# Per-gather completion semaphores and paced issue for the embedding-row gathers

A Trainium2 kernel in raw Bass, reviewed for correctness before it was run.

## The reference

~~~python
import numpy as np
import jax
import jax.numpy as jnp
def _softmax(x, axis=-1):
    return jax.nn.softmax(x, axis=axis)
def _gelu(x):
    return jax.nn.gelu(x, approximate=True)
def _silu(x):
    return jax.nn.silu(x)
def _sigmoid(x):
    return jax.nn.sigmoid(x)
def _layernorm(x, axis=-1, eps=1e-05):
    m = jnp.mean(x, axis=axis, keepdims=True)
    v = jnp.var(x, axis=axis, keepdims=True)
    return (x - m) / jnp.sqrt(v + eps)
def _scatter_add(tgt, idx, src, axis=0):
    return tgt.at[idx].add(src)
def _segment_sum(src, seg, n):
    return jax.ops.segment_sum(src, seg, n)
kernel_name = 'mk_dlrm_tower_d1_rec_r8_5bc315'
def setup_inputs(seed: int=0):
    np.random.seed(seed)
    _w = jnp.asarray
    def _rec_inputs():
        import jax
        import jax.numpy as jnp
        _tk = jax.random.key(seed)
        ids = jnp.stack([jax.random.randint(jax.random.fold_in(_tk, 200 + f), (512,), 0, v, jnp.int32) for f, v in enumerate([12500, 1000, 1250, 12500, 125000, 1250, 12500, 12500, 1250, 1000, 1000, 1000, 1250, 1250, 1250, 1000, 1250, 12500, 1250, 1250, 1250, 1000, 1000, 1250, 1250, 1000])], axis=1)
        tbl_0 = 0.05 * jax.random.normal(jax.random.fold_in(_tk, 500 + 0), (12500, 128), jnp.float32)
        tbl_1 = 0.05 * jax.random.normal(jax.random.fold_in(_tk, 500 + 1), (1000, 128), jnp.float32)
        tbl_2 = 0.05 * jax.random.normal(jax.random.fold_in(_tk, 500 + 2), (1250, 128), jnp.float32)
        tbl_3 = 0.05 * jax.random.normal(jax.random.fold_in(_tk, 500 + 3), (12500, 128), jnp.float32)
        tbl_4 = 0.05 * jax.random.normal(jax.random.fold_in(_tk, 500 + 4), (125000, 128), jnp.float32)
        tbl_5 = 0.05 * jax.random.normal(jax.random.fold_in(_tk, 500 + 5), (1250, 128), jnp.float32)
        tbl_6 = 0.05 * jax.random.normal(jax.random.fold_in(_tk, 500 + 6), (12500, 128), jnp.float32)
        tbl_7 = 0.05 * jax.random.normal(jax.random.fold_in(_tk, 500 + 7), (12500, 128), jnp.float32)
        tbl_8 = 0.05 * jax.random.normal(jax.random.fold_in(_tk, 500 + 8), (1250, 128), jnp.float32)
        tbl_9 = 0.05 * jax.random.normal(jax.random.fold_in(_tk, 500 + 9), (1000, 128), jnp.float32)
        tbl_10 = 0.05 * jax.random.normal(jax.random.fold_in(_tk, 500 + 10), (1000, 128), jnp.float32)
        tbl_11 = 0.05 * jax.random.normal(jax.random.fold_in(_tk, 500 + 11), (1000, 128), jnp.float32)
        tbl_12 = 0.05 * jax.random.normal(jax.random.fold_in(_tk, 500 + 12), (1250, 128), jnp.float32)
        tbl_13 = 0.05 * jax.random.normal(jax.random.fold_in(_tk, 500 + 13), (1250, 128), jnp.float32)
        tbl_14 = 0.05 * jax.random.normal(jax.random.fold_in(_tk, 500 + 14), (1250, 128), jnp.float32)
        tbl_15 = 0.05 * jax.random.normal(jax.random.fold_in(_tk, 500 + 15), (1000, 128), jnp.float32)
        tbl_16 = 0.05 * jax.random.normal(jax.random.fold_in(_tk, 500 + 16), (1250, 128), jnp.float32)
        tbl_17 = 0.05 * jax.random.normal(jax.random.fold_in(_tk, 500 + 17), (12500, 128), jnp.float32)
        tbl_18 = 0.05 * jax.random.normal(jax.random.fold_in(_tk, 500 + 18), (1250, 128), jnp.float32)
        tbl_19 = 0.05 * jax.random.normal(jax.random.fold_in(_tk, 500 + 19), (1250, 128), jnp.float32)
        tbl_20 = 0.05 * jax.random.normal(jax.random.fold_in(_tk, 500 + 20), (1250, 128), jnp.float32)
        tbl_21 = 0.05 * jax.random.normal(jax.random.fold_in(_tk, 500 + 21), (1000, 128), jnp.float32)
        tbl_22 = 0.05 * jax.random.normal(jax.random.fold_in(_tk, 500 + 22), (1000, 128), jnp.float32)
        tbl_23 = 0.05 * jax.random.normal(jax.random.fold_in(_tk, 500 + 23), (1250, 128), jnp.float32)
        tbl_24 = 0.05 * jax.random.normal(jax.random.fold_in(_tk, 500 + 24), (1250, 128), jnp.float32)
        tbl_25 = 0.05 * jax.random.normal(jax.random.fold_in(_tk, 500 + 25), (1000, 128), jnp.float32)
        _rk = jax.random.fold_in(_tk, 7)
        r_dense_features = -0.000520686 + 1.00062 * jax.random.normal(jax.random.fold_in(_rk, 101), (512, 128), jnp.float32)
        W_top1 = 0.0405887 * jax.random.normal(jax.random.fold_in(_tk, 801), (607, 512), jnp.float32)
        W_top2 = 0.0441942 * jax.random.normal(jax.random.fold_in(_tk, 802), (512, 256), jnp.float32)
        W_top3 = 0.0625 * jax.random.normal(jax.random.fold_in(_tk, 803), (256, 1), jnp.float32)
        b_top1 = jnp.zeros((512,), jnp.float32)
        b_top2 = jnp.zeros((256,), jnp.float32)
        return (r_dense_features, ids, tbl_0, tbl_1, tbl_2, tbl_3, tbl_4, tbl_5, tbl_6, tbl_7, tbl_8, tbl_9, tbl_10, tbl_11, tbl_12, tbl_13, tbl_14, tbl_15, tbl_16, tbl_17, tbl_18, tbl_19, tbl_20, tbl_21, tbl_22, tbl_23, tbl_24, tbl_25, W_top1, b_top1, W_top2, b_top2, W_top3)
    r_dense_features, ids, tbl_0, tbl_1, tbl_2, tbl_3, tbl_4, tbl_5, tbl_6, tbl_7, tbl_8, tbl_9, tbl_10, tbl_11, tbl_12, tbl_13, tbl_14, tbl_15, tbl_16, tbl_17, tbl_18, tbl_19, tbl_20, tbl_21, tbl_22, tbl_23, tbl_24, tbl_25, W_top1, b_top1, W_top2, b_top2, W_top3 = _rec_inputs()
    def _L0_rec_setup():
        import jax, jax.numpy as jnp
        import numpy as np
        NUM_SPARSE = 26
        EMBED_DIM = 128
        BATCH = 2048
        key = jax.random.key(seed)
        k1, k2 = jax.random.split(key)
        dense_features = jax.random.normal(k1, (BATCH, EMBED_DIM), dtype=jnp.float32)
        sparse_features = jax.random.normal(k2, (BATCH, NUM_SPARSE, EMBED_DIM), dtype=jnp.float32)
        return {'dense_features': dense_features, 'sparse_features': sparse_features}
    _L0_rec_all = _L0_rec_setup()
    _L0_rec_in = {k: v for k, v in _L0_rec_all.items() if k in ()}
    del _L0_rec_all
    return {'r_dense_features': r_dense_features, 'ids': ids, 'tbl_0': tbl_0, 'tbl_1': tbl_1, 'tbl_2': tbl_2, 'tbl_3': tbl_3, 'tbl_4': tbl_4, 'tbl_5': tbl_5, 'tbl_6': tbl_6, 'tbl_7': tbl_7, 'tbl_8': tbl_8, 'tbl_9': tbl_9, 'tbl_10': tbl_10, 'tbl_11': tbl_11, 'tbl_12': tbl_12, 'tbl_13': tbl_13, 'tbl_14': tbl_14, 'tbl_15': tbl_15, 'tbl_16': tbl_16, 'tbl_17': tbl_17, 'tbl_18': tbl_18, 'tbl_19': tbl_19, 'tbl_20': tbl_20, 'tbl_21': tbl_21, 'tbl_22': tbl_22, 'tbl_23': tbl_23, 'tbl_24': tbl_24, 'tbl_25': tbl_25, 'W_top1': W_top1, 'b_top1': b_top1, 'W_top2': W_top2, 'b_top2': b_top2, 'W_top3': W_top3}
def reference(r_dense_features, ids, tbl_0, tbl_1, tbl_2, tbl_3, tbl_4, tbl_5, tbl_6, tbl_7, tbl_8, tbl_9, tbl_10, tbl_11, tbl_12, tbl_13, tbl_14, tbl_15, tbl_16, tbl_17, tbl_18, tbl_19, tbl_20, tbl_21, tbl_22, tbl_23, tbl_24, tbl_25, W_top1, b_top1, W_top2, b_top2, W_top3):
    import jax
    import jax.numpy as jnp
    def _L0_rec_ref(dense_features, sparse_features):
        import jax, jax.numpy as jnp
        import numpy as np
        NUM_SPARSE = 26
        EMBED_DIM = 128
        BATCH = 2048
        F = NUM_SPARSE + 1
        combined = jnp.concatenate([dense_features[:, None, :], sparse_features], axis=1)
        interactions = jnp.einsum('bfd,bgd->bfg', combined, combined)
        iu, ju = jnp.triu_indices(F, k=1)
        interactions_flat = interactions[:, iu, ju]
        return jnp.concatenate([dense_features, interactions_flat], axis=1)
    e = jnp.stack([tbl_0[ids[:, 0]], tbl_1[ids[:, 1]], tbl_2[ids[:, 2]], tbl_3[ids[:, 3]], tbl_4[ids[:, 4]], tbl_5[ids[:, 5]], tbl_6[ids[:, 6]], tbl_7[ids[:, 7]], tbl_8[ids[:, 8]], tbl_9[ids[:, 9]], tbl_10[ids[:, 10]], tbl_11[ids[:, 11]], tbl_12[ids[:, 12]], tbl_13[ids[:, 13]], tbl_14[ids[:, 14]], tbl_15[ids[:, 15]], tbl_16[ids[:, 16]], tbl_17[ids[:, 17]], tbl_18[ids[:, 18]], tbl_19[ids[:, 19]], tbl_20[ids[:, 20]], tbl_21[ids[:, 21]], tbl_22[ids[:, 22]], tbl_23[ids[:, 23]], tbl_24[ids[:, 24]], tbl_25[ids[:, 25]]], axis=1)
    z = _L0_rec_ref(r_dense_features, e)
    z = z.reshape(z.shape[0], -1)
    h = jnp.concatenate([z, r_dense_features], axis=1)
    h = jnp.maximum(h @ W_top1 + b_top1, 0.0)
    h = jnp.maximum(h @ W_top2 + b_top2, 0.0)
    y = h @ W_top3
    return y
_drawn_inputs = setup_inputs
def setup_inputs(seed=0):
    import zlib
    import numpy as np
    out = dict(_drawn_inputs(seed))
    spreads = {'b_top1': (0.0, 0.1), 'b_top2': (0.0, 0.1)}
    factors = {}
    for name, (base, spread) in spreads.items():
        noise = np.random.default_rng([zlib.crc32(name.encode()), seed]).standard_normal(out[name].shape)
        drawn = base * np.exp(spread * noise) if base else spread * noise
        out[name] = jnp.asarray(drawn.astype(out[name].dtype))
    for name, factor in factors.items():
        out[name] = (out[name] * factor).astype(out[name].dtype)
    return out
~~~

## The kernel before

This version passed the check below.

~~~python
import concourse.bass as bass
from concourse import mybir
from contextlib import ExitStack
F32 = mybir.dt.float32
F32R = mybir.dt.float32r
I32 = mybir.dt.int32
ACT = mybir.ActivationFunctionType
ALU = mybir.AluOpType
P = 128
B = 512
TILES = B // P
ROWS = [12500, 1000, 1250, 12500, 125000, 1250, 12500, 12500, 1250, 1000, 1000, 1000, 1250,
        1250, 1250, 1000, 1250, 12500, 1250, 1250, 1250, 1000, 1000, 1250, 1250, 1000]
NTAB = len(ROWS)
NF = NTAB + 1
SLOTS = 32
ONE_HOT = [1, 9, 10, 11, 2, 15, 5, 21, 22, 25]
GATHERED = [f for f in range(NTAB) if f not in ONE_HOT]
KP = P
CHUNKS = [-(-ROWS[f] // P) for f in ONE_HOT]
MAXC = max(CHUNKS)
CHUNK0 = [sum(CHUNKS[:i]) for i in range(len(ONE_HOT) + 1)]
NOH, NG = len(ONE_HOT), len(GATHERED)
SLOT_FEATURE = [0] + [f + 1 for f in GATHERED] + [f + 1 for f in ONE_HOT]
GROUPS_AHEAD = 5
UNIT = 32
NCK = B // UNIT
PER_GATHER = P // UNIT
GROUP = NG // PER_GATHER
assert GROUP * PER_GATHER == NG and NG * UNIT == B
NG_COL = NF
QUADS = P // 32
Q = P // QUADS
CHUNK_Q = 8
NCH = Q // CHUNK_Q
FLAT_W = NF - 1
FLAT = NF * FLAT_W
BAND = 14
BAND_ROWS = NF
NBAND = BAND_ROWS * BAND
KT, KR = 3, 9 * BAND
ONE_AT = NBAND - BAND
assert KT * KR == NBAND and BAND_ROWS * NF - BAND < FLAT + BAND
def band_pair(n):
    if n >= ONE_AT:
        return (NF - 1, n - ONE_AT - 1) if n > ONE_AT else None
    row, e = divmod(n, BAND)
    return divmod(NF * (row + 1) - BAND + e, FLAT_W)
HALVES, HB = 2, B // 2
H1, H2 = 512, 256
N1, N2 = H1 // P, H2 // P
K1 = KT + 1
OH_RING, IDS_RING = 8, 4
WARM_UP = 9
def pair_rows_of_w1():
    rows, seen = [], set()
    for k in range(KT):
        for pair in [band_pair(n) for n in range(k * KR, (k + 1) * KR)] + [None] * (P - KR):
            row = None
            if pair and pair[0] != pair[1]:
                i, j = sorted(SLOT_FEATURE[s] for s in pair)
                if (i, j) not in seen:
                    seen.add((i, j))
                    row = P + i * NF - i * (i + 1) // 2 + (j - i - 1)
            rows.append(row)
    assert len(seen) == NF * (NF - 1) // 2
    return rows
BIAS_ROW = ONE_AT // KR * P + ONE_AT % KR
ACT_CHUNK = [(i, c) for i in range(NOH) for c in ((4, 8) if CHUNKS[i] > 8 else (5,))]
DVE_CHUNK = [(i, c) for i in range(NOH) for c in range(CHUNKS[i]) if (i, c) not in ACT_CHUNK]
def chunks_made(chunks, i):
    return len([k for k in chunks if k[0] <= i])
PIECES = [[(0, 4), (4, CHUNKS[0])]] + [[(0, c)] for c in CHUNKS[1:]]
def pieces_split(i, c=None):
    return sum(len(p) for p in PIECES[:i]) + len([p for p in PIECES[i] if c is None or p[0] <= c])
AFTER_TABLE = {1: 0, 2: 1, 3: 2, 4: 3, 5: 4, 7: 5, 8: 6, 9: 7}
LOOK_ORDER = [("dense",)] + [("group", c) for c in AFTER_TABLE.values()]
LOOK_ORDER += [("group", 8), ("group", 9), ("turn", 0), ("group", 10), ("group", 11), ("turn", 1)]
LOOK_ORDER += [("group", 12), ("turn", 2), ("group", 13), ("group", 14), ("group", 15)]
LOOK_ORDER += [("layer2", 0, 0), ("layer2", 0, 1), ("turn", 3), ("layer3", 0)]
LOOK_ORDER += [("layer2", 1, 0), ("layer2", 1, 1), ("layer3", 1)]
LOOK = {what: n for n, what in enumerate(LOOK_ORDER)}
assert [k[1] for k in LOOK_ORDER if k[0] == "group"] == list(range(NCK))
def look_on_act(what):
    return what[0] == "layer2" or (what[0] == "group" and what[1] % 2 == 1)
LOOK_ACT = [w for w in LOOK_ORDER if look_on_act(w)]
LOOK_DVE = [w for w in LOOK_ORDER if not look_on_act(w)]
LATE_ORDER = [("table", i) for i in range(NOH)]
for _h in range(HALVES):
    LATE_ORDER += [("layer1", _h, 0), ("layer1", _h, 1)]
LATE = {what: n for n, what in enumerate(LATE_ORDER)}
def late_on_act(what):
    return what[0] == "table"
LATE_ACT = [w for w in LATE_ORDER if late_on_act(w)]
LATE_DVE = [w for w in LATE_ORDER if not late_on_act(w)]
ROWS_OUT = 3 * 32 + NF
def build(nc, dense, ids_rows, ids_bcast, gathered, padded, w1, w2, b2, w3, out):
    with ExitStack() as ctx:
        def sb(name, shape, dt=F32):
            return ctx.enter_context(nc.sbuf_tensor(name, shape, dt))
        def sem(name):
            return ctx.enter_context(nc.semaphore(name))
        idx_parts = sb("idx_parts", [P, 2, NCK * GROUP], I32)
        idx = sb("idx", [P, NCK * GROUP], I32)
        ids = sb("ids", [P, IDS_RING, B], I32)
        row0 = {c: sb(f"row_of_partition_{c}", [P, c]) for c in sorted(set(CHUNKS))}
        x_rows = sb("x_rows", [P, TILES, P])
        e_rows = sb("e_rows", [P, GROUPS_AHEAD, GROUP, P])
        table = sb("table", [P, 2, MAXC, P])
        table_hi = sb("table_hi", [P, 2, MAXC, P], F32R)
        table_lo = sb("table_lo", [P, 2, MAXC, P], F32R)
        onehot = sb("onehot", [P, OH_RING, B], F32R)
        distance = sb("distance", [P, 2, B])
        eT = sb("eT", [P, B, SLOTS])
        x_hi = sb("x_hi", [P, B], F32R)
        x_lo = sb("x_lo", [P, B], F32R)
        dots = sb("dots", [P, 2, NG_COL, Q])
        flip = sb("flip", [P, NG_COL, Q])
        flat = sb("flat", [P, NF - BAND + NF * (BAND_ROWS - 1)])
        band = sb("band", [P, 2, NBAND])
        pT_hi = sb("pT_hi", [P, KT, HB], F32R)
        pT_lo = sb("pT_lo", [P, KT, HB], F32R)
        w1_raw = sb("w1_raw", [P, K1 + 1, H1])
        w1_hi = sb("w1_hi", [P, K1, H1], F32R)
        w1_lo = table_lo[:, :, :, :].rearrange("p a c d -> p (a c d)")[:, 0:K1 * H1].rearrange(
            "p (k n) -> p k n", n=H1)
        w2_raw = sb("w2_raw", [P, N1, H2])
        w2_hi = sb("w2_hi", [P, N1, H2], F32R)
        w2_lo = onehot[:, 4:6, :].rearrange("p a (k n) -> p (a k) n", n=H2)
        w3_sb = sb("w3_sb", [P, N2])
        b2_sb = sb("b2_sb", [P, N2])
        h1_hi = onehot[:, 0:2, :].rearrange("p a (k b) -> p (a k) b", b=HB)
        h1_lo = onehot[:, 2:4, :].rearrange("p a (k b) -> p (a k) b", b=HB)
        h2 = sb("h2", [P, N2, HB])
        y = sb("y", [1, B])
        ident = sb("ident", [P, P])
        one_col = sb("one_col", [P, P])
        look = ctx.enter_context(nc.psum_tensor("look", [P, 2, B], F32))
        gram = ctx.enter_context(nc.psum_tensor("gram", [P, 2, CHUNK_Q, P], F32))
        late = ctx.enter_context(nc.psum_tensor("late", [P, 2, B], F32))
        idx_in = sem("idx_in")
        ids_in = [sem(f"ids_in{k}") for k in range(IDS_RING)]
        table0_in = [sem(f"table0_in{k}") for k in range(2)]
        table_in = [sem(f"table_in{k}") for k in range(2)]
        x_in = sem("x_in")
        w_in = sem("w_in")
        rows_in = [sem(f"rows_in{c}") for c in range(NCK)]
        idx_ready = sem("idx_ready")
        y_out = sem("y_out")
        ident_ready = sem("ident_ready")
        row0_ready = sem("row0_ready")
        pads_ready = sem("pads_ready")
        hi_ready = sem("hi_ready")
        lo_ready = sem("lo_ready")
        distance_ready = sem("distance_ready")
        dots_zero = sem("dots_zero")
        flip_ready = sem("flip_ready")
        flat_ready = sem("flat_ready")
        band_ready = sem("band_ready")
        band_one = sem("band_one")
        act_warm = sem("act_warm")
        onehot_act = sem("onehot_act")
        onehot_dve = sem("onehot_dve")
        onehot_used = sem("onehot_used")
        look_full = sem("look_full")
        look_act = sem("look_act")
        look_dve = sem("look_dve")
        x_hi_ready = sem("x_hi_ready")
        w_sum = sem("w_sum")
        w_hi = sem("w_hi")
        w_lo = sem("w_lo")
        gram_full = sem("gram_full")
        dots_act = sem("dots_act")
        dots_dve = sem("dots_dve")
        late_full = sem("late_full")
        late_act = sem("late_act")
        late_dve = sem("late_dve")
        pT_hi_ready = sem("pT_hi_ready")
        h1_hi_ready = sem("h1_hi_ready")
        block = ctx.enter_context(nc.Block())
        def wait_look_done(eng, what):
            if look_on_act(what):
                eng.wait_ge(look_act, LOOK_ACT.index(what) + 1)
            else:
                eng.wait_ge(look_dve, LOOK_DVE.index(what) + 1)
        def wait_look_full(eng, what):
            eng.wait_ge(look_full, LOOK[what] + 1)
        def wait_late_done(eng, what):
            if late_on_act(what):
                eng.wait_ge(late_act, LATE_ACT.index(what) + 1)
            else:
                eng.wait_ge(late_dve, LATE_DVE.index(what) + 1)
        def wait_late_full(eng, what):
            eng.wait_ge(late_full, LATE[what] + 1)
        def wait_onehot_free(eng, free):
            if free < 0:
                return
            k = max(a for a in range(NOH) if CHUNK0[a] <= free)
            if free == CHUNK0[k + 1] - 1:
                wait_late_full(eng, ("table", k))
            else:
                eng.wait_ge(onehot_used, free + 1 - k)
        @block.sync
        def _(sp):
            def load_table(i):
                c = CHUNKS[i]
                if i >= 2:
                    sp.wait_ge(lo_ready, pieces_split(i - 2))
                sp.dma_start(table[0:KP, i % 2, 0:c, :],
                             padded[i].rearrange("(p c) d -> p c d", c=c)).then_inc(table_in[i % 2], 16)
            def load_ids(i):
                if i >= IDS_RING:
                    sp.wait_ge(onehot_dve, chunks_made(DVE_CHUNK, i - IDS_RING))
                    sp.wait_ge(onehot_act, chunks_made(ACT_CHUNK, i - IDS_RING))
                sp.dma_start(ids[:, i % IDS_RING, :], ids_bcast[ONE_HOT[i]:ONE_HOT[i] + 1, :].to_broadcast([P, B])
                             ).then_inc(ids_in[i % IDS_RING], 16)
            load_ids(0)
            for k, (a, c) in enumerate(PIECES[0]):
                sp.dma_start(table[0:KP, 0, a:c, :], padded[0].rearrange(
                    "(p c) d -> p c d", c=CHUNKS[0])[:, a:c, :]).then_inc(table0_in[k], 16)
            load_ids(1)
            load_table(1)
            sp.dma_start(x_rows[:, :, :], dense.rearrange("(t p) d -> p t d", p=P)).then_inc(x_in, 16)
            load_ids(2)
            load_ids(3)
            for i in range(2, NOH):
                load_table(i)
                if i + 2 < NOH:
                    load_ids(i + 2)
                if i == NOH - 1:
                    sp.dma_start(w1_raw[:, :, :], w1).then_inc(w_in, 16)
                    sp.dma_start(w2_raw[:, :, :], w2).then_inc(w_in, 16)
                    sp.dma_start(b2_sb[:, :], b2).then_inc(w_in, 16)
                    sp.dma_start(w3_sb[:, :], w3).then_inc(w_in, 16)
            wait_look_done(sp, ("layer3", HALVES - 1))
            sp.dma_start(out, y[:, :]).then_inc(y_out, 16)
            sp.wait_ge(y_out, 16)
        @block.gpsimd
        def _(pool):
            for c in sorted(row0):
                pool.iota(row0[c][:, :], pattern=[[1, c]], base=0, channel_multiplier=c,
                          allow_small_or_imprecise_dtypes=True).then_inc(row0_ready, 1)
            pool.memset(one_col[:, :], 1.0).then_inc(ident_ready, 1)
            pool.wait_ge(ident_ready, 1)
            pool.affine_select(out=ident[:, :], in_=one_col[:, :], compare_op=ALU.is_equal, fill=0.0,
                               base=0, pattern=[[-1, P]], channel_multiplier=1).then_inc(ident_ready, 1)
            pool.wait_ge(idx_ready, 1)
            for c in range(NCK):
                if c >= GROUPS_AHEAD:
                    wait_look_full(pool, ("group", c - GROUPS_AHEAD))
                for k in range(GROUP):
                    n = c * GROUP + k
                    pool.indirect_dma_start(
                        out=e_rows[:, c % GROUPS_AHEAD, k, :], out_offset=None, in_=gathered[:, :],
                        in_offset=bass.IndirectOffsetOnAxis(ap=idx[:, n:n + 1], axis=0)
                    ).then_inc(rows_in[c], 16)
        eT_flat = eT[:, :, :].rearrange("d b s -> d (b s)")
        @block.tensor
        def _(pe):
            def look_bank(what):
                n = LOOK[what]
                if n >= 2:
                    wait_look_done(pe, LOOK_ORDER[n - 2])
                return look[:, n % 2, :]
            def late_bank(what):
                n = LATE[what]
                if n >= 2:
                    wait_late_done(pe, LATE_ORDER[n - 2])
                return late[:, n % 2, :]
            def turn_dense():
                pe.wait_ge(ident_ready, 2)
                pe.wait_ge(x_in, 16)
                bank = look_bank(("dense",))
                for t in range(TILES):
                    last = pe.transpose(bank[:, t * P:(t + 1) * P], x_rows[:, t, :], ident[:, :])
                last.then_inc(look_full, 1)
            def one_hot_product(i):
                bank = late_bank(("table", i))
                for c in range(CHUNKS[i]):
                    if c in [a for a, _ in PIECES[i]]:
                        pe.wait_ge(hi_ready, pieces_split(i, c))
                        pe.wait_ge(lo_ready, pieces_split(i, c))
                    if (i, c) in ACT_CHUNK:
                        pe.wait_ge(onehot_act, ACT_CHUNK.index((i, c)) + 1)
                    else:
                        pe.wait_ge(onehot_dve, DVE_CHUNK.index((i, c)) + 1)
                    hot = onehot[0:KP, (CHUNK0[i] + c) % OH_RING, :]
                    pe.matmul(bank, table_hi[0:KP, i % 2, c, :], hot, start=c == 0, stop=False)
                    last = pe.matmul(bank, table_lo[0:KP, i % 2, c, :], hot, start=False, stop=c == CHUNKS[i] - 1)
                    if c < CHUNKS[i] - 1:
                        last.then_inc(onehot_used, 1)
                last.then_inc(late_full, 1)
            def turn_group(c):
                bank = look_bank(("group", c))
                pe.wait_ge(rows_in[c], 16 * GROUP)
                for k in range(GROUP):
                    last = pe.transpose(bank[:, k * P:(k + 1) * P], e_rows[:, c % GROUPS_AHEAD, k, :], ident[:, :])
                last.then_inc(look_full, 1)
            def gram_chunk(n):
                upto = LOOK["group", n]
                if n == 0:
                    wait_late_done(pe, ("table", NOH - 1))
                    pe.wait_ge(pads_ready, 1)
                pe.wait_ge(look_act, len([w for w in LOOK_ACT if LOOK[w] <= upto]))
                pe.wait_ge(look_dve, len([w for w in LOOK_DVE if LOOK[w] <= upto]))
                if n >= 2:
                    pe.wait_ge(dots_act, n - 1)
                    pe.wait_ge(dots_dve, n - 1)
                for q in range(CHUNK_Q):
                    b = n * UNIT + q * QUADS
                    last = pe.matmul(gram[0:ROWS_OUT, n % 2, q, 0:QUADS * NG_COL],
                                     eT_flat[:, b * SLOTS:b * SLOTS + ROWS_OUT],
                                     eT[:, b:b + QUADS, 0:NG_COL], start=True, stop=True)
                last.then_inc(gram_full, 1)
            def turn_pairs(t):
                bank = look_bank(("turn", t))
                pe.wait_ge(band_ready, 2 * (t + 1))
                for k in range(KT):
                    last = pe.transpose(bank[0:KR, k * P:(k + 1) * P], band[:, t % 2, k * KR:(k + 1) * KR], ident[:, :])
                last.then_inc(look_full, 1)
            def layer1_out(bank, n):
                return bank[:, (n % 2) * HB:(n % 2 + 1) * HB]
            def layer1_dense(h):
                if h == 0:
                    pe.wait_ge(w_hi, K1)
                    pe.wait_ge(w_lo, K1)
                cols = slice(h * HB, (h + 1) * HB)
                for i in range(2):
                    bank = late_bank(("layer1", h, i))
                    for n in (2 * i, 2 * i + 1):
                        o, rows = layer1_out(bank, n), slice(n * P, (n + 1) * P)
                        pe.matmul(o, w1_hi[:, KT, rows], x_hi[:, cols], start=n % 2 == 0, stop=False,
                                  skip_group_check=True)
                        pe.matmul(o, w1_lo[:, KT, rows], x_hi[:, cols], start=False, stop=False,
                                  skip_group_check=True)
                        pe.matmul(o, w1_hi[:, KT, rows], x_lo[:, cols], start=False, stop=False,
                                  skip_group_check=True)
            def layer1_pairs(h):
                def products(i, weights, pairs, last_of_bank):
                    bank = late[:, LATE["layer1", h, i] % 2, :]
                    for n in (2 * i, 2 * i + 1):
                        rows = slice(n * P, (n + 1) * P)
                        for k in range(KT):
                            for w in weights:
                                last = pe.matmul(layer1_out(bank, n), w[0:KR, k, rows], pairs[0:KR, k, :], start=False,
                                                 stop=last_of_bank and k == KT - 1, skip_group_check=True)
                    return last
                for i in range(2):
                    if i == 0:
                        pe.wait_ge(pT_hi_ready, 2 * (h + 1))
                    products(i, (w1_hi, w1_lo), pT_hi, False)
                    if i == 0:
                        wait_look_done(pe, ("turn", 2 * h + 1))
                    products(i, (w1_hi,), pT_lo, True).then_inc(late_full, 1)
            def layer2(h):
                if h == 0:
                    pe.wait_ge(w_hi, K1 + N1)
                    pe.wait_ge(w_lo, K1 + N1)
                banks = [look_bank(("layer2", h, n)) for n in range(N2)]
                def step(n, k):
                    o = banks[n][:, 0:HB]
                    rows = slice(n * P, (n + 1) * P)
                    pe.matmul(o, w2_hi[:, k, rows], h1_hi[:, k, :], start=k == 0, stop=False)
                    pe.matmul(o, w2_hi[:, k, rows], h1_lo[:, k, :], start=False, stop=False)
                    return pe.matmul(o, w2_lo[:, k, rows], h1_hi[:, k, :], start=False, stop=k == N1 - 1)
                wait_late_done(pe, ("layer1", h, 0))
                for n in range(N2):
                    for k in (0, 1):
                        step(n, k)
                wait_late_done(pe, ("layer1", h, 1))
                for n in range(N2):
                    for k in (2, 3):
                        last = step(n, k)
                    last.then_inc(look_full, 1)
            def layer3(h):
                bank = look_bank(("layer3", h))
                for k in range(N2):
                    wait_look_done(pe, ("layer2", h, k))
                    last = pe.matmul(bank[0:1, 0:HB], w3_sb[:, k:k + 1], h2[:, k, :], start=k == 0, stop=k == N2 - 1)
                last.then_inc(look_full, 1)
            pe.wait_ge(ident_ready, 2)
            for _ in range(WARM_UP):
                pe.matmul(gram[:, 0, 0, :], ident[:, :], ident[:, :], start=True, stop=True)
            for i in range(NOH):
                one_hot_product(i)
                if i in AFTER_TABLE:
                    turn_group(AFTER_TABLE[i])
                if i == 0:
                    turn_dense()
            gram_chunk(0)
            gram_chunk(1)
            turn_group(8)
            gram_chunk(2)
            gram_chunk(3)
            gram_chunk(4)
            gram_chunk(5)
            turn_group(9)
            gram_chunk(6)
            turn_pairs(0)
            gram_chunk(7)
            turn_group(10)
            gram_chunk(8)
            gram_chunk(9)
            turn_group(11)
            gram_chunk(10)
            turn_pairs(1)
            layer1_dense(0)
            gram_chunk(11)
            layer1_pairs(0)
            turn_group(12)
            gram_chunk(12)
            turn_pairs(2)
            turn_group(13)
            gram_chunk(13)
            layer1_dense(1)
            turn_group(14)
            gram_chunk(14)
            turn_group(15)
            gram_chunk(15)
            layer2(0)
            turn_pairs(3)
            layer3(0)
            layer1_pairs(1)
            layer2(1)
            layer3(1)
        def group_copy(eng, copy, c, done):
            what = ("group", c)
            wait_look_full(eng, what)
            copy(eT[:, c * UNIT:(c + 1) * UNIT, 1:1 + NG],
                 look[:, LOOK[what] % 2, :].rearrange("d (f b) -> d b f", f=NG)).then_inc(done, 1)
        def dots_copy(copy, t, c, j):
            n = t * NCH + c
            rows = slice(32 * j, min(32 * j + 32, ROWS_OUT))
            q0 = c * CHUNK_Q
            return copy(dots[rows, t % 2, :, q0:q0 + CHUNK_Q],
                        gram[rows, n % 2, :, j * NG_COL:(j + 1) * NG_COL].rearrange("f q g -> f g q"))
        def turned(t):
            cols = slice(t % 2 * P, (t % 2 + 1) * P)
            src = look[0:KR, LOOK["turn", t] % 2, 0:KT * P].rearrange("p (k j q) -> p k j q", k=KT, j=QUADS)
            return [src] + [x[0:KR, :, cols].rearrange("p k (q j) -> p k j q", j=QUADS) for x in (pT_hi, pT_lo)]
        def w_piece(k):
            if k < K1:
                return w1_raw[:, k, :], w1_hi[:, k, :], w1_lo[:, k, :]
            return w2_raw[:, k - K1, :], w2_hi[:, k - K1, :], w2_lo[:, k - K1, :]
        @block.scalar
        def _(act):
            def copy(dst, src):
                return act.activation(dst, src, ACT.Copy)
            def split_hi(i):
                if i >= 2:
                    wait_late_full(act, ("table", i - 2))
                for k, (a, c) in enumerate(PIECES[i]):
                    if i == 0:
                        act.wait_ge(table0_in[k], 16)
                    else:
                        act.wait_ge(table_in[i % 2], 16 * (i // 2 + i % 2))
                    copy(table_hi[0:KP, i % 2, a:c, :], table[0:KP, i % 2, a:c, :]).then_inc(hi_ready, 1)
            def one_hot(i, c):
                n = ACT_CHUNK.index((i, c))
                free = CHUNK0[i] + c - OH_RING
                act.activation(distance[0:KP, n % 2, :], ids[0:KP, i % IDS_RING, :], ACT.Abs,
                               bias=row0[CHUNKS[i]][0:KP, c:c + 1], scale=-1.0).then_inc(distance_ready, 1)
                wait_onehot_free(act, free)
                act.wait_ge(distance_ready, n + 1)
                act.activation(onehot[0:KP, (free + OH_RING) % OH_RING, :], distance[0:KP, n % 2, :], ACT.Relu,
                               bias=1.0, scale=-1.0).then_inc(onehot_act, 1)
            def table_copy(i):
                wait_late_full(act, ("table", i))
                copy(eT[:, :, 1 + NG + i], late[:, LATE["table", i] % 2, :]).then_inc(late_act, 1)
            act.dma_start(idx_parts[:, :, :], ids_rows).then_inc(idx_in, 16)
            act.wait_ge(band_one, 1)
            copy(distance[0:1, 0, 0:1], band[0:1, 0, ONE_AT:ONE_AT + 1]).then_inc(act_warm, 1)
            act.wait_ge(row0_ready, len(row0))
            split_hi(0)
            def group(c):
                group_copy(act, copy, c, look_act)
            def early_group(i):
                if i in AFTER_TABLE and look_on_act(("group", AFTER_TABLE[i])):
                    group(AFTER_TABLE[i])
            def one_hots(i):
                act.wait_ge(ids_in[i % IDS_RING], 16 * (i // IDS_RING + 1))
                for a, c in ACT_CHUNK:
                    if a == i:
                        one_hot(i, c)
            act.wait_ge(act_warm, 1)
            one_hots(0)
            for i in range(NOH):
                if i + 1 < NOH:
                    split_hi(i + 1)
                if i == 1:
                    wait_look_full(act, ("dense",))
                    bank = look[:, LOOK["dense",] % 2, :]
                    copy(eT[:, :, 0], bank)
                    copy(x_hi[:, :], bank).then_inc(x_hi_ready, 1)
                if i >= 1:
                    table_copy(i - 1)
                early_group(i - 1)
                if i + 1 < NOH:
                    one_hots(i + 1)
            table_copy(NOH - 1)
            early_group(NOH - 1)
            act.wait_ge(w_in, 16 * 4)
            act.wait_ge(w_sum, 1)
            def dots_chunk(n):
                t, c = divmod(n, NCH)
                if t >= 2 and c == 0:
                    act.wait_ge(flip_ready, t - 1)
                act.wait_ge(gram_full, n + 1)
                dots_copy(copy, t, c, 0)
                dots_copy(copy, t, c, 1).then_inc(dots_act, 1)
            def w_split(k):
                raw, hi, _ = w_piece(k)
                copy(hi, raw).then_inc(w_hi, 1)
            def turn_hi(t):
                if t == 2:
                    wait_late_full(act, ("layer1", 0, 1))
                wait_look_full(act, ("turn", t))
                src, hi, _ = turned(t)
                copy(hi, src).then_inc(pT_hi_ready, 1)
            def h1_split(h):
                if h:
                    wait_look_full(act, ("layer2", h - 1, N2 - 1))
                for i in range(2):
                    wait_late_full(act, ("layer1", h, i))
                    act.activation(h1_hi[:, 2 * i:2 * i + 2, :], late[:, LATE["layer1", h, i] % 2, :].rearrange(
                        "n (k b) -> n k b", k=2), ACT.Relu).then_inc(h1_hi_ready, 1)
            def h2_relu(h):
                if h:
                    wait_look_full(act, ("layer3", h - 1))
                for n in range(N2):
                    wait_look_full(act, ("layer2", h, n))
                    act.activation(h2[:, n, :], look[:, LOOK["layer2", h, n] % 2, 0:HB],
                                   ACT.Relu, bias=b2_sb[:, n:n + 1]).then_inc(look_act, 1)
            for n in range(6):
                dots_chunk(n)
                w_split(n)
            group(9)
            dots_chunk(6)
            w_split(6)
            turn_hi(0)
            dots_chunk(7)
            w_split(7)
            dots_chunk(8)
            dots_chunk(9)
            group(11)
            dots_chunk(10)
            turn_hi(1)
            dots_chunk(11)
            h1_split(0)
            dots_chunk(12)
            turn_hi(2)
            group(13)
            dots_chunk(13)
            dots_chunk(14)
            group(15)
            dots_chunk(15)
            h2_relu(0)
            turn_hi(3)
            h1_split(1)
            h2_relu(1)
        @block.vector
        def _(dve):
            copy = dve.tensor_copy
            def split_lo(i):
                for a, c in PIECES[i]:
                    dve.wait_ge(hi_ready, pieces_split(i, a))
                    dve.tensor_tensor(table_lo[0:KP, i % 2, a:c, :], table[0:KP, i % 2, a:c, :],
                                      table_hi[0:KP, i % 2, a:c, :].bitcast(F32), ALU.subtract
                                      ).then_inc(lo_ready, 1)
            def one_hot(i, c):
                n = CHUNK0[i] + c
                wait_onehot_free(dve, n - OH_RING)
                dve.tensor_scalar(onehot[0:KP, n % OH_RING, :], ids[0:KP, i % IDS_RING, :],
                                  row0[CHUNKS[i]][0:KP, c:c + 1], None, ALU.is_equal).then_inc(onehot_dve, 1)
            dve.memset(band[:, :, ONE_AT:ONE_AT + 1], 1.0).then_inc(band_one, 1)
            dve.memset(eT[:, :, NF:SLOTS], 0.0).then_inc(pads_ready, 1)
            dve.wait_ge(idx_in, 16)
            dve.tensor_tensor(idx[:, :], idx_parts[:, 0, :], idx_parts[:, 1, :], ALU.add).then_inc(idx_ready, 1)
            dve.wait_ge(row0_ready, len(row0))
            def group(c):
                group_copy(dve, copy, c, look_dve)
            def early_group(i):
                if i in AFTER_TABLE and not look_on_act(("group", AFTER_TABLE[i])):
                    group(AFTER_TABLE[i])
            def one_hots(i, mine):
                for c in mine:
                    one_hot(i, c)
            mine = [c for a, c in DVE_CHUNK if a == 0]
            dve.wait_ge(ids_in[0], 16)
            one_hots(0, mine[:2])
            split_lo(0)
            one_hots(0, mine[2:])
            for i in range(NOH):
                if i + 1 < NOH:
                    split_lo(i + 1)
                    dve.wait_ge(ids_in[(i + 1) % IDS_RING], 16 * ((i + 1) // IDS_RING + 1))
                    one_hots(i + 1, [c for a, c in DVE_CHUNK if a == i + 1])
                if i == 1:
                    dve.wait_ge(x_hi_ready, 1)
                    dve.tensor_tensor(x_lo[:, :], look[:, LOOK["dense",] % 2, :], x_hi[:, :].bitcast(F32),
                                      ALU.subtract).then_inc(look_dve, 1)
                if i == 2:
                    dve.memset(dots[3 * 32:, :, :, :], 0.0).then_inc(dots_zero, 1)
                early_group(i - 1)
            dve.wait_ge(w_in, 16 * 4)
            dve.tensor_tensor(w1_raw[:, KT, :], w1_raw[:, KT, :], w1_raw[:, KT + 1, :], ALU.add
                              ).then_inc(w_sum, 1)
            early_group(NOH - 1)
            def dots_chunk(n):
                t, c = divmod(n, NCH)
                if n == 0:
                    dve.wait_ge(dots_zero, 1)
                dve.wait_ge(gram_full, n + 1)
                dots_copy(copy, t, c, 2)
                dots_copy(copy, t, c, 3).then_inc(dots_dve, 1)
            def w_split(k):
                raw, hi, lo = w_piece(k)
                dve.wait_ge(w_hi, k + 1)
                dve.tensor_tensor(lo, raw, hi.bitcast(F32), ALU.subtract).then_inc(w_lo, 1)
            def flip_tile(t):
                if t >= 2:
                    wait_look_full(dve, ("turn", t - 2))
                dve.wait_ge(dots_act, (t + 1) * NCH)
                dve.wait_ge(dots_dve, (t + 1) * NCH)
                dve.transpose(flip[:, :, :], dots[:, t % 2, :, :]).then_inc(flip_ready, 1)
                dve.wait_ge(flip_ready, t + 1)
                copy(flat[:, 0:FLAT].rearrange("p (g f) -> p g f", f=FLAT_W), flip[:, :, 0:FLAT_W]).then_inc(flat_ready, 1)
                copy(band[:, t % 2, ONE_AT + 1:], flip[:, NF - 1, 0:BAND - 1]).then_inc(band_ready, 1)
                dve.wait_ge(flat_ready, t + 1)
                copy(band[:, t % 2, 0:ONE_AT].rearrange("p (g e) -> p g e", e=BAND),
                     flat[:, NF - BAND:].rearrange("p (g e) -> p g e", e=NF)[:, :, 0:BAND]).then_inc(band_ready, 1)
            def turn_lo(t):
                dve.wait_ge(pT_hi_ready, t + 1)
                src, hi, lo = turned(t)
                dve.tensor_tensor(lo, src, hi.bitcast(F32), ALU.subtract).then_inc(look_dve, 1)
            def h1_rest(h):
                for i in range(2):
                    dve.wait_ge(h1_hi_ready, 2 * h + i + 1)
                    rows = slice(2 * i, 2 * i + 2)
                    dve.scalar_tensor_tensor(out=h1_lo[:, rows, :],
                                             in0=late[:, LATE["layer1", h, i] % 2, :].rearrange(
                                                 "n (k b) -> n k b", k=2),
                                             scalar=0.0, in1=h1_hi[:, rows, :].bitcast(F32),
                                             op0=ALU.max, op1=ALU.subtract).then_inc(late_dve, 1)
            def y_copy(h):
                wait_look_full(dve, ("layer3", h))
                copy(y[0:1, h * HB:(h + 1) * HB], look[0:1, LOOK["layer3", h] % 2, 0:HB]).then_inc(look_dve, 1)
            dots_chunk(0)
            w_split(0)
            dots_chunk(1)
            w_split(1)
            group(8)
            dots_chunk(2)
            w_split(2)
            dots_chunk(3)
            w_split(3)
            flip_tile(0)
            for n in (4, 5, 6):
                dots_chunk(n)
                w_split(n)
            turn_lo(0)
            dots_chunk(7)
            w_split(7)
            flip_tile(1)
            group(10)
            dots_chunk(8)
            dots_chunk(9)
            dots_chunk(10)
            turn_lo(1)
            dots_chunk(11)
            flip_tile(2)
            h1_rest(0)
            group(12)
            dots_chunk(12)
            turn_lo(2)
            dots_chunk(13)
            group(14)
            dots_chunk(14)
            dots_chunk(15)
            flip_tile(3)
            turn_lo(3)
            y_copy(0)
            h1_rest(1)
            y_copy(1)
def kernel(**inputs):
    import numpy as np
    import concourse.bacc as bacc
    from concourse.bass_utils import run_bass_kernel_spmd
    ids = np.ascontiguousarray(inputs["ids"])
    w1 = np.ascontiguousarray(inputs["W_top1"])
    npairs = NF * (NF - 1) // 2
    w1_rows = np.zeros(((K1 + 1) * P, H1), w1.dtype)
    w1_rows[BIAS_ROW] = inputs["b_top1"]
    for n, r in enumerate(pair_rows_of_w1()):
        if r is not None:
            w1_rows[n] = w1[r]
    w1_rows[KT * P:K1 * P] = w1[0:P]
    w1_rows[K1 * P:] = w1[P + npairs:]
    bases = np.cumsum([0] + [ROWS[f] for f in GATHERED])[:NG]
    order = ids[:, GATHERED].reshape(NCK, UNIT, GROUP, PER_GATHER).transpose(3, 1, 0, 2).reshape(P, NCK * GROUP)
    starts = np.broadcast_to(bases.reshape(1, GROUP, PER_GATHER, 1), (NCK, GROUP, PER_GATHER, UNIT))
    starts = starts.transpose(2, 3, 0, 1).reshape(P, NCK * GROUP).astype(ids.dtype)
    arrays = {
        "dense": np.ascontiguousarray(inputs["r_dense_features"]),
        "ids_rows": np.ascontiguousarray(np.stack([order, starts], axis=1)),
        "ids_bcast": np.ascontiguousarray(ids.T),
        "w1": np.ascontiguousarray(w1_rows.reshape(K1 + 1, P, H1).transpose(1, 0, 2)),
        "w2": np.ascontiguousarray(np.asarray(inputs["W_top2"]).reshape(N1, P, H2).transpose(1, 0, 2)),
        "b2": np.ascontiguousarray(np.asarray(inputs["b_top2"]).reshape(N2, P).T),
        "w3": np.ascontiguousarray(np.asarray(inputs["W_top3"]).reshape(N2, P).T),
    }
    arrays["gathered"] = np.concatenate([np.asarray(inputs[f"tbl_{f}"]) for f in GATHERED], axis=0)
    for f, c in zip(ONE_HOT, CHUNKS):
        rows = np.asarray(inputs[f"tbl_{f}"])
        arrays[f"tbl_{f}"] = np.zeros((P * c, P), rows.dtype)
        arrays[f"tbl_{f}"][:ROWS[f]] = rows
    nc = bacc.Bacc("TRN2", target_bir_lowering=False, num_devices=1)
    ap = {name: nc.dram_tensor(f"in_{name}", a.shape, mybir.dt.from_np(a.dtype), kind="ExternalInput").ap()
          for name, a in arrays.items()}
    out = nc.dram_tensor("out_y", (1, B), F32, kind="ExternalOutput").ap()
    build(nc, ap["dense"], ap["ids_rows"], ap["ids_bcast"], ap["gathered"],
          [ap[f"tbl_{f}"] for f in ONE_HOT], ap["w1"], ap["w2"], ap["b2"], ap["w3"], out)
    r = run_bass_kernel_spmd(nc, [{f"in_{name}": a for name, a in arrays.items()}], core_ids=[0])
    return r.results[0]["out_y"].reshape(B, 1)
~~~

## The change

The change replaces the one semaphore per group of gathers with a ring of twenty, one for each slot of `e_rows`. TensorE can then transpose each gathered block as soon as that block has landed, instead of waiting for all four of its group. From group 9 on, the Pool queue also holds itself to two gathers in flight by waiting for gather `n - IN_FLIGHT` before it issues gather `n`. The aim is that late gathers arrive in order and take less of the DMA engines while other loads run.

~~~diff
--- before.py
+++ after.py
@@ -23,8 +23,9 @@
 NOH, NG = len(ONE_HOT), len(GATHERED)
 SLOT_FEATURE = [0] + [f + 1 for f in GATHERED] + [f + 1 for f in ONE_HOT]
 GROUPS_AHEAD = 5
 UNIT = 32
+PACED_FROM, IN_FLIGHT = 9, 2
 NCK = B // UNIT
 PER_GATHER = P // UNIT
 GROUP = NG // PER_GATHER
 assert GROUP * PER_GATHER == NG and NG * UNIT == B
@@ -143,9 +144,9 @@
         table0_in = [sem(f"table0_in{k}") for k in range(2)]
         table_in = [sem(f"table_in{k}") for k in range(2)]
         x_in = sem("x_in")
         w_in = sem("w_in")
-        rows_in = [sem(f"rows_in{c}") for c in range(NCK)]
+        gather_in = [sem(f"gather_in{k}") for k in range(GROUPS_AHEAD * GROUP)]
         idx_ready = sem("idx_ready")
         y_out = sem("y_out")
         ident_ready = sem("ident_ready")
         row0_ready = sem("row0_ready")
@@ -249,12 +250,15 @@
                 if c >= GROUPS_AHEAD:
                     wait_look_full(pool, ("group", c - GROUPS_AHEAD))
                 for k in range(GROUP):
                     n = c * GROUP + k
+                    if c >= PACED_FROM:
+                        before = n - IN_FLIGHT
+                        pool.wait_ge(gather_in[before % len(gather_in)], 16 * (before // len(gather_in) + 1))
                     pool.indirect_dma_start(
                         out=e_rows[:, c % GROUPS_AHEAD, k, :], out_offset=None, in_=gathered[:, :],
                         in_offset=bass.IndirectOffsetOnAxis(ap=idx[:, n:n + 1], axis=0)
-                    ).then_inc(rows_in[c], 16)
+                    ).then_inc(gather_in[n % len(gather_in)], 16)
         eT_flat = eT[:, :, :].rearrange("d b s -> d (b s)")
         @block.tensor
         def _(pe):
             def look_bank(what):
@@ -291,10 +295,11 @@
                         last.then_inc(onehot_used, 1)
                 last.then_inc(late_full, 1)
             def turn_group(c):
                 bank = look_bank(("group", c))
-                pe.wait_ge(rows_in[c], 16 * GROUP)
                 for k in range(GROUP):
+                    n = c * GROUP + k
+                    pe.wait_ge(gather_in[n % len(gather_in)], 16 * (n // len(gather_in) + 1))
                     last = pe.transpose(bank[:, k * P:(k + 1) * P], e_rows[:, c % GROUPS_AHEAD, k, :], ident[:, :])
                 last.then_inc(look_full, 1)
             def gram_chunk(n):
                 upto = LOOK["group", n]
~~~

## The check

The check is the build for the chip, then a run in the instruction-level simulator with its race detector on. The run must end, and the outputs must be finite and agree with the reference within bounds. The ways it can end:

A. it passes
B. a data race: two accesses to the same memory (SBUF, PSUM or DRAM) that nothing orders, a PSUM bank conflict among them
C. a semaphore race: a wait that different increments can meet, or an increment or clear that is not ordered with a wait and can change what the wait sees
D. deadlock or hang: instructions wait on each other for ever, whether the build finds the cycle, the simulator stops, or the run times out
E. NaN or inf turns up in an output or on the way
F. wrong values: finite, but they differ from the reference by more than the check allows
G. a read of memory that was never written or still holds another tile's data, or an access out of bounds
H. the build refuses the kernel: no space, an operand or instruction that the hardware rules do not allow, or a check of the builder such as low-precision accumulation
I. the chip stops the program with an error

## The review, before the run

**Sizes.** `NG` is 16, `UNIT` 32, `NCK` 16, `PER_GATHER` 4 and `GROUP` 4. There are 64 gathers, n = 0..63, and 5·4 = 20 semaphores. Gather n writes `e_rows[:, c % GROUPS_AHEAD, k, :]`. Since (4c+k) mod 20 = 4(c mod 5)+k, semaphore `n % 20` belongs to exactly one slot of `e_rows`.

**Reuse of a semaphore (least trusted place).** Each semaphore serves gathers n, n+20, n+40 and, for the first four, n+60. Two gathers in flight on one semaphore would make a wait ambiguous.
- Gather n+20 belongs to group c+5. Pool issues it only after `wait_look_full(pool, ("group", c - GROUPS_AHEAD))`, which here names group c.
- `look_full` for group c rises on the last transpose of `turn_group(c)`. By then TensorE has passed all four `pe.wait_ge(gather_in[...])` of that group.
- So gather n's sixteen increments have landed and been waited for before n+20 can start. At most one gather is in flight per semaphore.

**Second waiter on the same semaphore.** Pool waits for `before = n - 2`. The next increment of that semaphore comes from gather n+18, which Pool itself issues later in program order. No increment can overtake this wait.

**Counts.**
- First paced gather: n = 36, before = 34, semaphore 14, target 16·2 = 32. Gathers 14 and 34 supply exactly 32.
- Last paced gather: n = 63, before = 61, semaphore 1, target 64. Gathers 1, 21, 41 and 61 supply 64.
- TensorE for n = 60: semaphore 0, target 64, from gathers 0, 20, 40 and 60.
- TensorE for n = 19: semaphore 19, target 16, from gather 19 alone.

**Data in `e_rows`.**
- Read after write: each transpose of slot k directly follows the wait for its own gather. The DMA page of the Trainium skill says that only the full count of 16 means that all data has landed, and every target is a full multiple.
- Write after read: the unchanged `look_full` wait covers all four transposes of the group that last used the slots.
- Write after write: the same chain covers this, since the older gather was waited for before `look_full` rose.

**Deadlock.** The pacing wait names a gather already issued, which needs nothing further from any engine. Pool's other wait names group c−5, and TensorE turns groups 0..15 in ascending order. TensorE's group c therefore needs only gathers whose release came from an earlier group. The order of `look_full` increments matches `LOOK_ORDER`: dense, 0–7, 8, 9, turn 0, 10, 11, turn 1, 12, turn 2, 13, 14, 15. There is no cycle.

**PSUM.** TensorE may now pause between the four transposes of one `look` bank. The bank was claimed by `look_bank`, and its readers wait for `look_full`, which still rises only on the last transpose. A longer hold exposes nothing.

**Leftover names.** `rows_in` had three uses: its definition, the increment and the TensorE wait. All three are replaced. `PACED_FROM` and `IN_FLIGHT` are module constants, and `GROUP` is defined before `build` runs.

**Semaphore budget.** The change goes from 16 to 20 here, about 63 in the kernel, against 256 per core.

**Build rules.** An indirect DMA preceded by a wait already existed for c ≥ 5. Two waits ahead of one instruction occur elsewhere, for instance in `one_hot_product`. Several engines waiting on one semaphore is also established, as with `look_full`.

**Numerics, layouts and index arithmetic.** These are untouched. The gather source, the `idx` column and the destination slice are the same expressions. Every slot that is read has been written by its gather.

**Timing shifts.** Late gathers may arrive later. Every consumer is held by a semaphore, so this can change speed but not order.

Chances: A 95%, B 1%, C 2%, D 1%, E 0%, F 0.3%, G 0.2%, H 0.4%, I 0.1%.

Forecast: A

## The result

The version passed the check. It also gave the right result on a Trainium2 chip.

## An earlier try

An earlier version of this change failed with a semaphore race:

~~~text
SemaphoreRace: PE (I-413) waits for semaphore $111 gather_in0 >= 16, which can be met by Pool (I-111) (incremented it to 16) and also by Pool (I-159) (incremented it to 48): on hardware the wait may pass after either.
~~~

From that version to this one:

~~~diff
--- before.py
+++ after.py
@@ -145,7 +145,7 @@
         table_in = [sem(f"table_in{k}") for k in range(2)]
         x_in = sem("x_in")
         w_in = sem("w_in")
-        gather_in = [sem(f"gather_in{k}") for k in range(2 * GROUP)]
+        gather_in = [sem(f"gather_in{k}") for k in range(GROUPS_AHEAD * GROUP)]
         idx_ready = sem("idx_ready")
         y_out = sem("y_out")
         ident_ready = sem("ident_ready")
~~~

## Why

**One gather in flight per semaphore.** The ring has `GROUPS_AHEAD * GROUP` = 5·4 = 20 semaphores. Gather n increments `gather_in[n % len(gather_in)]`, and the next gather on that semaphore is n+20, which belongs to group c+5. Before any gather of that group, Pool executes `wait_look_full(pool, ("group", c - GROUPS_AHEAD))`, which for it names group c.

TensorE raises `look_full` for group c on the last transpose of `turn_group(c)`, after its waits on all four gathers. So the wait for gather n has passed before gather n+20 can add to the count. The targets fit: `16 * (n // len(gather_in) + 1)` gives 16, 32, 48 and, for n = 60 to 63 only, 64.

**The slip that broke it.** The earlier try differed in one line, `gather_in = [sem(f"gather_in{k}") for k in range(2 * GROUP)]`, a ring of eight. Pool waits for `look_full` only from `c >= GROUPS_AHEAD`, so gathers 0 to 19 are issued with no wait between them. With eight semaphores, gathers 0, 8 and 16 all land on `gather_in0`, bringing it to 16, 32 and 48.

The tool named this case: the wait for `gather_in0 >= 16` could be met by the increment to 16 and also by the one to 48. The second is the third gather on that semaphore, gather 16. The pacing gives no help there, since it starts at group 9, gather 36.

The Trainium skill's page "DMA: Bandwidth & Descriptors" gives the physical reason. A DMA's sixteen increments come from engines that finish independently, so two DMAs in flight on one semaphore can together reach a count before either has fully landed. By counting, any modulo ring shorter than 20 puts two of the first twenty gathers on one semaphore (not run for other sizes).

**The second waiter.** Pool waits for `before = n - IN_FLIGHT`. That semaphore's next increment, where one is left (n+18 below 64), comes from gather n+18, which Pool issues later in its own order, so nothing can overtake this wait. For n = 36 the target is 32 on semaphore 14, from gathers 14 and 34. For n = 63 it is 64 on semaphore 1, from gathers 1, 21, 41 and 61.

**The row buffer.** `e_rows[:, c % GROUPS_AHEAD, k, :]` has the same period of 20, so each slot has its own semaphore. Each transpose follows the wait for its own gather. The `look_full` wait keeps a new gather off a slot until TensorE has read it. Waiting once per group on its first gather alone would have left the other three slots unordered (not run).

**No hang.** In Pool's order, gather n−2 stands before the pacing wait that names it. In TensorE's order, `turn_group(c-5)` stands before `turn_group(c)`, and of the gathers it needs only those that Pool issued before its wait for group c−5. Neither engine waits on something the other places later.

**Not settled.** No run varies `PACED_FROM` or `IN_FLIGHT`, and no timing is shown, so whether pacing helps is open. The tool text does not say why it named the increment to 48 and not the one to 32. Whether the ring of eight would have given wrong values on a chip was not run.

## On a chip

A simulator pass alone leaves open the order and spacing in which the DMA engines' separate increments arrive on a chip; that they finish independently rests on the Trainium skill's page "DMA: Bandwidth & Descriptors". Here the version also gave the right result on a Trainium2 chip, though nothing shown says over how many runs.

## The review in hindsight

The forecast of A was right. The deciding step was the paragraph "Reuse of a semaphore (least trusted place)", which found the next user of each semaphore, gather n+20, and the wait that releases it, and concluded "At most one gather is in flight per semaphore." The earlier try failed on exactly this property with a ring of eight, so the least trust was put in the right place.

The check of the second waiter was also needed, because Pool's pacing wait is a new reader of the same counts; n+18 standing later in Pool's own order closes it. The worked targets for n = 36, 63, 60 and 19 agree with the code. No real flaw shows in the review.

## What to carry to other kernels

When DMA completions are spread over a ring of semaphores, count how many DMAs the issuing queue may start before its first wait on the consumer; a ring shorter than that can put two DMAs in flight on one semaphore. Tie the ring length to the buffer's depth, as `GROUPS_AHEAD * GROUP` does, so that the wait that frees a slot can also free its semaphore, and check that the consumer has waited for that slot's DMA before it gives the signal. For every waiter on a semaphore, find the next increment after its target and what keeps that increment from changing what the wait sees; for the ring here, that is a line that keeps it behind the wait. Pacing that begins late in a loop does not protect the early trips.
